# A change to a kernel

A Trainium2 kernel in raw Bass. Each change is traced through the code before it is run; then its result is given, and at the end why.

## The inputs

From the reference program:

~~~python
kernel_name = 'mk_audio_tower_d1_tok_audfeat1024_r4_675259'
~~~

The reference program's inputs, by name, type and shape:

~~~text
x: float32 [8, 750, 256]
L0_tok_W: float32 [256, 768]
L0_tok_b: float32 [256]
L0_attn_Wk: float32 [256, 256]
L0_attn_Wq: float32 [256, 256]
L0_attn_Wv: float32 [256, 256]
L0_attn_Wp: float32 [256, 256]
L0_attn_bp: float32 [256]
L0_ffn_w1: float32 [4, 256, 1024]
L0_ffn_b1: float32 [4, 1024]
L0_ffn_w2: float32 [4, 1024, 256]
L0_ffn_b2: float32 [4, 256]
L0_ffn_wr: float32 [256, 4]
L0_ffn_br: float32 [4]
~~~

## The kernel

This version passes the check below. Parts that the changes do not touch are left out, as marked.

~~~python
import numpy as np
import concourse.bass as bass
import concourse.mybir as mybir
from contextlib import ExitStack
fp32, fp32r, bf16 = mybir.dt.float32, mybir.dt.float32r, mybir.dt.bfloat16
i32, u32 = mybir.dt.int32, mybir.dt.uint32
ALU = mybir.AluOpType
ACT = mybir.ActivationFunctionType
AX = mybir.AxisListType
NB, T_IN, D = 8, 750, 256
SHIFTS = (0, 3, 6)
T = T_IN - SHIFTS[-1]
NT = 6
TT = T // NT
HALF = T // 2
NH, DH = 16, 16
NG, HG = 4, 4
KC = D // 128
EPS = 1e-5
NEG = -1.0e30
NE, TOP, H = 4, 2, 1024
NM = H // 128
DA = D + NE
XW = D + 8
CAP = NB * T + 384
BIG = 1 << 20
GATE_STEPS, PLACE_STEPS = 15, 11
assert TT * NT == T and TT <= 128 and HALF <= 512
K_PARTS = (0, 0, 0, 1, 1, 2)
Q_PARTS = (0, 1, 2, 0, 1, 0)
ROWS = DH * len(K_PARTS)
NPART = 3
MX = ([(5, h, 1, s * HALF, HALF) for h in range(HG) for s in range(2)]
      + [(4, h, 1, s * 310, 310) for h in range(HG) for s in range(2)]
      + [(i, h, 1, 0, (i + 1) * TT) for i in (3, 2) for h in range(HG)]
      + [(1, h, 2, 0, 2 * TT) for h in (0, 2)]
      + [(0, 0, 4, 0, TT)])
ST = ([[(0, h, s * HALF, HALF)] for h in range(HG) for s in range(2)]
      + [[(1, h, TT + s * 310, 310)] for h in range(HG) for s in range(2)]
      + [[(2, h, 2 * TT, 4 * TT)] for h in range(HG)]
      + [[(3, h, 3 * TT, 3 * TT), (5, h, 5 * TT, TT)] for h in range(HG)]
      + [[(4, h, 4 * TT, 2 * TT), (4, h + 1, 4 * TT, 2 * TT)] for h in (0, 2)])
NMX, NST = len(MX), len(ST)
MXB, STB = 3, 2
assert (NG * NMX) % MXB == 0 and (NG * NST) % STB == 0
PV_ORDER = (0, 1, 2, 3, 5, 4)
PV_AFTER = (8, 16, 20, 24, 24, 26)
LEAD = 12
PV_LAG = 4
def later(value):
    return not isinstance(value, int) or value > 0
def mx_events(first, last):
    for u in range(first, last):
        yield "mx", u
        g, k = divmod(u, NMX)
        if g and k in (1, 3, 4):
            yield {1: "mx_row", 3: "mx_turn", 4: "mx_neg"}[k], g - 1
def front_events():
    yield "x_load", 0
    yield "x", 0
    for i in range(NT):
        yield "tok", i
    yield "x_load", 1
    yield "x", 1
    yield "norm_scale", 0
    yield "h1_store", 0
    for n in range(4):
        yield "turn", n
    for m in range(KC):
        for n in range(4):
            yield "qk", 4 * m + n
        yield "load_stack", 2 * m
        yield "load_stack", 2 * m + 1
    yield from mx_events(0, NMX + LEAD)
def pv_events(g):
    for o in range(NT):
        yield NST * g + PV_AFTER[o] + PV_LAG, ("pv", (g, o))
    yield NST * (g + 1) + PV_LAG + 1, ("pv_copy", g)
def body_events(first, last):
    beside = {}
    def put(s, *event):
        beside.setdefault(s, []).append(event)
    for g in range(-1 if not first else 0, NG):
        for s, event in pv_events(g):
# ... lines 85 to 171 left out
        yield "scatter", i
def over_batches(eng, emit):
    emit(front_events(), 0, 0)
    for b in range(NB):
        emit(bank_in_turn(body_events(b == 0, b == NB - 1)), b, b + 1)
    emit(tail_events(), NB, NB + 1)
def attention_phase(nc, xT, tokWT, tokW, tokb, wkT, wqT, wvT, wpT, wp, bp, bcols, wr, br, wall, h1_s, qk_s, r_s, out, ws, xs, base):
    with ExitStack() as es:
        def sb(name, shape, dt=fp32):
            return es.enter_context(nc.sbuf_tensor(name, shape, dt))
        def ps(name, shape):
            return es.enter_context(nc.psum_tensor(name, shape, fp32))
        def sem(name):
            return es.enter_context(nc.semaphore(name))
        tokw = [sb(f"tokw{p}", [128, 3 * KC, DA], fp32r) for p in range(2)]
        qkvw = [sb(f"qkvw{p}", [128, 3 * KC, D], fp32r) for p in range(2)]
        projw = sb("projw", [128, KC, DA])
        tokb_row = sb("tokb_row", [TT, DA])
        bp_row = sb("bp_row", [TT, DA])
        ident = sb("ident", [128, 128])
        mask_row = sb("mask_row", [TT, T], bf16)
        unused = sb("unused", [TT, 2, 4 * TT], bf16)
        power = sb("power", [TT, NT])
        xraw = sb("xraw", [128, KC, T_IN])
        xp = [sb(f"xp{p}", [128, KC, T_IN], fp32r) for p in range(2)]
        h1 = sb("h1", [TT, NT, DA])
        stats = sb("stats", [TT, NT, 6])
        mv = sb("mv", [TT, NT, 2])
        veps = sb("veps", [TT, NT])
        rstd = sb("rstd", [TT, NT])
        xn = sb("xn", [TT, NT, D])
        xnT = [sb(f"xnT{p}", [128, KC, T], fp32r) for p in range(2)]
        parts = sb("parts", [128, 2, NPART, HALF], bf16)
        rest = sb("rest", [128, 2, HALF])
        kst = [sb(f"kst{g}", [ROWS + NPART, HG, T], bf16) for g in range(NG)]
        qst = [sb(f"qst{g}", [ROWS + NPART, HG, T], bf16) for g in range(NG)]
        vaug = sb("vaug", [TT, NT, NH, DH + 1])
        mxp = sb("mxp", [TT, 2, HG * NT, 2])
        mxg = sb("mxg", [TT, HG * NT])
        negm = sb("negm", [HG * NT, TT])
        negr = sb("negr", [HG * NT, TT])
        negp = sb("negp", [HG * NT, NPART, TT], bf16)
        prob = {0: sb("prob0", [128, HG, T]), 1: sb("prob1", [128, HG, T - TT]),
                2: sb("prob2", [TT, HG, 4 * TT]), 4: sb("prob4", [TT, HG, 2 * TT])}
        prob35 = sb("prob35", [TT, HG, 4 * TT])
        spare = sb("spare", [128, 4 * T])
        yT = spare[:, 0:2 * T].rearrange("p (c t) -> p c t", c=2)
        praw = spare[:, 2 * T:4 * T].rearrange("p (c t) -> p c t", c=2)
        sums = sb("sums", [2 * HG * NT, TT])
        invs = sb("invs", [2 * HG * NT, TT])
        invb = sb("invb", [128, T])
        res = sb("res", [TT, NT, DA])
        wr_sb = sb("wr_sb", [128, KC, NE])
        bcol = sb("bcol", [128, KC, 2])
        wr_sum = sb("wr_sum", [TT, NE])
        br_row = sb("br_row", [TT, NE])
        earlier = sb("earlier", [TT, TT], bf16)
        every = sb("every", [TT, TT], bf16)
        ones = sb("ones", [128, TT])
        before = sb("before", [TT, NE, NE])
        restart = sb("restart", [TT, NE, NT])
        wraw = sb("wraw", [128, 512])
        whi = sb("whi", [128, 512], fp32r)
        wlo = sb("wlo", [128, 512], fp32r)
        xrow = sb("xrow", [TT, NT, XW])
        stats2 = sb("stats2", [TT, NT, 6])
        mv2 = sb("mv2", [TT, NT, 2])
        veps2 = sb("veps2", [TT, NT])
        rstd2 = sb("rstd2", [TT, NT])
        logit = sb("logit", [TT, NT, NE])
# ... lines 242 to 253 left out
        place = sb("place", [TT, TOP, NT], i32)
        mxb = [ps(f"mxb{i}", [128, 512]) for i in range(MXB)]
        stb = [ps(f"stb{i}", [128, 512]) for i in range(STB)]
        pvb = ps("pvb", [128, 2, 512])
        pab = ps("pab", [128, 512])
        def sem(name):
            return es.enter_context(nc.semaphore(name))
        w_loaded, w_top, w_split = sem("w_loaded"), sem("w_top"), sem("w_split")
        rows_loaded, zeroed, consts = sem("rows_loaded"), sem("zeroed"), sem("consts")
        x_loaded, x_top, x_split = sem("x_loaded"), sem("x_top"), sem("x_split")
        tok_full, tok_evac, bn_done, aggr_done = sem("tok_full"), sem("tok_evac"), sem("bn_done"), sem("aggr_done")
# ... lines 265 to 294 left out
        def _(sp):
            sp.dma_start(tok_stage[:, :, 0:D], tokWT.rearrange("(c p) d -> p c d", p=128)).then_inc(w_loaded, 16)
            for n, w in enumerate((wkT, wqT, wvT)):
                sp.dma_start(qkv_stage[:, KC * n:KC * n + KC, :], w.rearrange("(c p) d -> p c d", p=128)).then_inc(w_loaded, 16)
            sp.dma_start(tokb_row[:, 0:D], tokb.partition_broadcast(TT)).then_inc(rows_loaded, 16)
# ... lines 300 to 306 left out
            def emit(events, b, a):
                for kind, n in events:
                    if kind == "qk":
                        sp.wait_ge(qk_low, a * 8 + n + 1)
                        for t in range(NPART):
                            sp.dma_start(qk_s[a, n // 2 % 2, 8 * (n // 4):8 * (n // 4) + 8, t, :,
                                              n % 2 * HALF:(n % 2 + 1) * HALF], parts[:, n % 2, t, :]).then_inc(parts_stored[n % 2], 16)
                    if kind in ("load_stack", "late_stack"):
                        to = a if kind == "load_stack" else b
                        for i in range(2):
                            sp.wait_ge(parts_stored[i], to * (4 * 16 * NPART) + 2 * 16 * NPART * (n // 2 + 1))
                        if later(to):
                            sp.wait_ge(st_full, to * (NG * NST) + (n + 1 - NG) * NST)
                        for at, t in enumerate(K_PARTS):
                            sp.dma_start(kst[n][DH * at:DH * at + DH, :, :],
                                         qk_s[to, 0, HG * n:HG * n + HG, t].rearrange("h r c -> r h c")).then_inc(stack_loaded[n], 16)
                        for at, r in ((0, 3), (3, 2), (5, 1)):
                            sp.dma_start(qst[n][DH * at:DH * (at + r), :, :],
                                         qk_s[to, 1, HG * n:HG * n + HG, 0:r].rearrange("h t r c -> (t r) h c")
                                         ).then_inc(stack_loaded[n], 16)
                    if kind == "fold":
                        at = b * NG + n
                        sp.wait_ge(pv_copied, at + 1)
                        if n % 2 == 0:
                            if later(at // NG):
                                sp.wait_ge(proj_full, at // NG * NT)
                            if later(at // 2):
                                sp.wait_ge(inv_ready, at // 2)
                        for h in range(HG):
                            rows = HG * (n % 2) + h
                            sp.dma_start(yT[DH * rows:DH * rows + DH, n % NG // 2, :],
                                         praw[2 * DH * h:2 * DH * h + DH, n % 2, :]).then_inc(folded[n % 2], 16)
                            sp.dma_start(sums[NT * rows:NT * rows + NT, :],
                                         praw[2 * DH * h + DH:2 * DH * h + DH + 1, n % 2, :]
                                         .rearrange("p (i q) -> p i q", i=NT)).then_inc(folded[n % 2], 16)
                    if kind == "spread_out":
                        sp.wait_ge(inv_ready, 2 * b + n + 1)
                        sp.dma_start(r_s[:, :], invs[:, :]).then_inc(inv_stored, 16)
                    if kind == "spread_in":
                        sp.wait_ge(inv_stored, 16 * (2 * b + n + 1))
                        if later(2 * b + n):
                            sp.wait_ge(scaled, 2 * b + n)
                        for h in range(2 * HG):
                            sp.dma_start(invb[DH * h:DH * h + DH, :],
                                         r_s[NT * h:NT * h + NT, :].rearrange("i q -> (i q)").partition_broadcast(DH)
                                         ).then_inc(invb_loaded, 16)
                    if kind == "mx_neg":
                        sp.wait_ge(neg_split, b * (4 * NG) + 4 * (n + 1))
                        for t in range(NPART):
                            sp.dma_start(qst[n % NG][ROWS + t:ROWS + t + 1, :, :]
                                         .rearrange("p h (i q) -> p (h i) q", i=NT), negp[:, t, :]).then_inc(negm_loaded, 16)
            over_batches(sp, emit)
            sp.wait_ge(h2_stored, NB * 16)
            sp.wait_ge(wsplit_stored, NB * 4 * 32)
        @block.gpsimd
        def _(pool):
            pool.memset(vaug[:, :, :, :], 1.0).then_inc(zeroed, 1)
            for m, v in ((ident, 0.0), (mask_row, 0.0), (power, -0.5)):
                pool.memset(m[:, :], v).then_inc(consts, 1)
            pool.wait_ge(consts, 3)
            pool.affine_select(out=ident[:, :], in_=ident[:, :], compare_op=ALU.not_equal, fill=1.0, base=0,
                               pattern=[[-1, 128]], channel_multiplier=1).then_inc(consts, 1)
            pool.affine_select(out=mask_row[:, T - TT:T], in_=mask_row[:, T - TT:T], compare_op=ALU.is_ge, fill=NEG, base=0,
                               pattern=[[-1, TT]], channel_multiplier=1).then_inc(consts, 1)
            pool.wait_ge(consts, 5)
            for g in range(NG):
                if g:
                    pool.wait_ge(consts, 5 + g)
                pool.memset(kst[g][ROWS:ROWS + NPART, :, :], 1.0).then_inc(consts, 1)
            pool.wait_ge(consts, 5 + NG)
            for m, v in ((earlier[:, :], 1.0), (every[:, :], 1.0), (ones[:, :], 1.0), (before[:, :, :], 1.0),
                         (restart[:, :, :], 1.0), (xrow[:, :, :], 0.0)):
                pool.memset(m, v).then_inc(route_consts, 1)
            for e in range(NE):
                pool.memset(base[:, e:e + 1], float(e * CAP)).then_inc(route_consts, 1)
            pool.wait_ge(route_consts, 10)
            pool.affine_select(out=earlier[:, :], in_=earlier[:, :], compare_op=ALU.is_gt, fill=0.0, base=0,
                               pattern=[[1, TT]], channel_multiplier=-1).then_inc(route_consts, 1)
            pool.affine_select(out=before[:, :, :], in_=before[:, :, :], compare_op=ALU.is_gt, fill=0.0, base=0,
                               pattern=[[1, NE], [-1, NE]], channel_multiplier=0).then_inc(route_consts, 1)
            pool.memset(restart[:, :, 0:1], 0.0).then_inc(route_consts, 1)
            pool.iota(token_id, pattern=[[TT, NT]], base=-T, channel_multiplier=1).then_inc(route_consts, 1)
            pool.wait_ge(route_consts, 14)
            def emit(events, b, a):
                for kind, n in events:
                    if kind == "x" and a + n < NB:
                        pool.wait_ge(x_loaded, (a + n + 1) * (16 * KC))
                        if a + n:
                            pool.wait_ge(tok_full, (a + n) * NT)
                        for c in range(KC):
                            pool.tensor_copy(xp[0][:, c, :], xraw[:, c, :]).then_inc(x_top, 1)
                            pool.wait_ge(x_top, (a + n) * KC + c + 1)
                            pool.tensor_tensor(xp[1][:, c, :], xraw[:, c, :], xp[0][:, c, :].bitcast(fp32),
                                               ALU.subtract).then_inc(x_split, 1)
                    if kind == "norm_scale":
                        pool.wait_ge(veps_ready, a + 1)
                        pool.tensor_tensor(rstd[:, :], veps[:, :], power[:, :], ALU.pow).then_inc(rstd_ready, 1)
                        pool.wait_ge(xn_ready, a * NT + NT)
                        if a == 0:
                            pool.wait_ge(rows_loaded, 16 * 3)
                            pool.wait_ge(extra_evac, 5)
                        pool.tensor_tensor(h1[:, :, :], h1[:, :, :],
                                           bp_row[:, :].unsqueeze(1).broadcast_to([TT, NT, DA]), ALU.add).then_inc(h1_bias, 1)
                    if kind == "norm2":
# ... lines 411 to 460 left out
        def _(act):
# ... lines 462 to 466 left out
            def emit(events, b, a):
                for kind, n in events:
                    if kind == "st":
                        g, k = divmod(n, NST)
                        j, h, q0, w = ST[k][0]
                        act.wait_ge(st_full, b * (NG * NST) + n + 1)
                        order = PV_ORDER.index(5 if j == 3 else j)
                        if later(b * (NG * NT) + (g - 1) * NT + order + 1):
                            act.wait_ge(pv_full, b * (NG * NT) + (g - 1) * NT + order + 1)
                        src = stb[n % STB][0:TT, 0:sum(c[3] for c in ST[k])]
                        if j == 4:
                            src = src.rearrange("p (h c) -> p h c", h=2)
# ... lines 479 to 481 left out
                        else:
                            dst = prob[j][0:TT, h, q0 - TT * j:q0 - TT * j + w]
                        act.activation(dst, src, ACT.Exp, scale=DH ** -0.5).then_inc(exp_done, 1)
                    if kind == "x_load" and a + n < NB:
# ... lines 486 to 506 left out
                    if kind == "wstore":
                        act.wait_ge(wlo_ready, b * 4 + n + 1)
                        for w, half in enumerate((whi, wlo)):
                            act.dma_start(ws[b, :, w, 512 * n:512 * n + 512], half[:, :].bitcast(fp32)).then_inc(wsplit_stored, 16)
                    if kind == "pv_copy":
                        at = b * NG + n
                        act.wait_ge(pv_full, (at + 1) * NT)
                        if at >= 2:
                            act.wait_ge(folded[n % 2], 16 * 2 * HG * (at // 2))
                        act.activation(praw[:, n % 2, :].rearrange("p (s c) -> p s c", s=2), pvb[:, :, 0:HALF],
                                       ACT.Copy).then_inc(pv_copied, 1)
# ... lines 518 to 520 left out
                            act.wait_ge(pv_full, b * (NG * NT))
                        act.activation(vaug[:, n, :, 0:DH], pab[0:TT, 0:D].rearrange("p (h r) -> p h r", r=DH),
                                       ACT.Copy).then_inc(v_evac, 1)
                    if kind == "turn":
                        act.wait_ge(turn_full, a * 4 + n + 1)
                        c, half = n % 2, n // 2
                        act.activation(xnT[0][:, c, half * HALF:(half + 1) * HALF], pab[:, 0:HALF], ACT.Copy).then_inc(turn_top, 1)
                    if kind == "qk":
                        act.wait_ge(qk_full, a * 8 + n + 1)
                        if later(a * 8 + n - 1):
                            act.wait_ge(parts_stored[n % 2], a * (4 * 16 * NPART) + 16 * NPART * (n // 2))
                        act.activation(parts[:, n % 2, 0, :], pab[:, 0:HALF], ACT.Copy).then_inc(qk_top, 1)
                    if kind == "count":
                        act.wait_ge(gate_step, (b - 1) * GATE_STEPS + 13)
                        if later(b - 1):
                            act.wait_ge(place_step, (b - 1) * PLACE_STEPS)
                        act.activation(tanh[:, :, :], margin[:, :, :], ACT.Tanh, scale=0.5).then_inc(tanh_ready, 1)
            over_batches(act, emit)
        @block.vector
        def _(dve):
            dve.memset(mxp[:, :, :, :], -3.0e38)
            dve.memset(pvb[:, :, :], 0.0).then_inc(pvb_clear, 1)
            dve.wait_ge(extra_full, 1)
            dve.tensor_copy(tok_stage[:, :, D:DA], pab[:, 0:24].rearrange("p (c e) -> p c e", e=NE)).then_inc(extra_evac, 1)
            dve.tensor_copy(projw[:, :, D:DA], pab[:, 24:32].rearrange("p (c e) -> p c e", e=NE)).then_inc(extra_evac, 1)
            dve.tensor_copy(tokb_row[:, D:DA], pab[0:TT, 40:44]).then_inc(extra_evac, 1)
            dve.tensor_copy(bp_row[:, D:DA], pab[0:TT, 44:48]).then_inc(extra_evac, 1)
            dve.tensor_copy(wr_sum[:, :], pab[0:TT, 48:52]).then_inc(extra_evac, 1)
            dve.wait_ge(extra_evac, 5)
            dve.wait_ge(w_top, 2)
            dve.tensor_tensor(tokw[1][:, :, :], tok_stage, tokw[0][:, :, :].bitcast(fp32), ALU.subtract).then_inc(w_split, 1)
            dve.tensor_tensor(qkvw[1][:, :, :], qkv_stage, qkvw[0][:, :, :].bitcast(fp32), ALU.subtract).then_inc(w_split, 1)
            dve.wait_ge(rows_loaded, 16 * 3)
            dve.wait_ge(extra_loaded, 16 * 5)
            dve.wait_ge(consts, 5 + NG)
            dve.wait_ge(route_consts, 14)
            def emit(events, b, a):
                for kind, n in events:
                    if kind == "tok":
                        dve.wait_ge(tok_full, a * NT + n + 1)
                        if n == 0 and later(a):
                            dve.wait_ge(h1_stored, a * 16)
                        dve.tensor_tensor(h1[:, n, :], pab[0:TT, 0:DA], tokb_row[:, :], ALU.add).then_inc(tok_evac, 1)
                        dve.wait_ge(tok_evac, a * NT + n + 1)
                        dve.bn_stats(stats[:, n, :], h1[:, n, 0:D]).then_inc(bn_done, 1)
                        if n == NT - 1:
                            dve.wait_ge(bn_done, a * NT + NT)
                            for i in range(NT):
                                dve.bn_aggr(mv[:, i, :], stats[:, i, :]).then_inc(aggr_done, 1)
                            dve.wait_ge(aggr_done, a * NT + NT)
                            dve.tensor_scalar(veps[:, :], mv[:, :, 1], EPS, None, ALU.add).then_inc(veps_ready, 1)
                    if kind == "norm_scale":
                        dve.wait_ge(rstd_ready, a + 1)
                        if later(a):
                            dve.wait_ge(turn_full, a * 4)
                        for i in range(NT):
                            dve.tensor_scalar(xn[:, i, :], h1[:, i, 0:D], mv[:, i, 0:1], rstd[:, i:i + 1],
                                              ALU.subtract, ALU.mult).then_inc(xn_ready, 1)
                    if kind == "turn":
                        dve.wait_ge(turn_top, a * 4 + n + 1)
                        c, half = n % 2, n // 2
                        dve.tensor_tensor(xnT[1][:, c, half * HALF:(half + 1) * HALF], pab[:, 0:HALF],
                                          xnT[0][:, c, half * HALF:(half + 1) * HALF].bitcast(fp32),
                                          ALU.subtract).then_inc(turn_evac, 1)
                    if kind == "qk":
                        dve.wait_ge(qk_top, a * 8 + n + 1)
                        if later(a * 8 + n - 1):
                            dve.wait_ge(qk_low, a * 8 + n - 1)
                        dve.tensor_tensor(rest[:, n % 2, :], pab[:, 0:HALF], parts[:, n % 2, 0, :],
                                          ALU.subtract).then_inc(qk_evac, 1)
                    if kind == "mx":
                        i, h, heads, k0, w = MX[n % NMX]
                        dve.wait_ge(mx_full, b * (NG * NMX) + n + 1)
                        slot = 1 if k0 else 0
                        if later(b * (NG * NMX) + n - 1):
                            dve.wait_ge(mx_red, b * (NG * NMX) + n - 1)
                        for e in range(heads):
                            src = mxb[n % MXB][0:TT, e * w:(e + 1) * w]
                            top = mxp[:, n // NMX % 2, (h + e) * NT + i, slot:slot + 1]
                            if k0 + w == (i + 1) * TT:
                                done = dve.tensor_tensor_reduce(out=unused[:, n % 2, e * w:(e + 1) * w], in0=src, in1=mask_row[:, T - w:T], scale=1.0,
                                                                scalar=-3.0e38, op0=ALU.add, op1=ALU.max, accum_out=top)
                            else:
                                done = dve.tensor_reduce(top, src, AX.X, ALU.max)
                        done.then_inc(mx_red, 1)
                    if kind == "mx_row":
                        dve.wait_ge(mx_red, b * (NG * NMX) + (n + 1) * NMX)
# ... lines 608 to 676 left out
                        with nc.allow_low_precision(reason="counts up to six"):
                            dve.tensor_reduce(rowsum[:, :], chosen[:, :, :], AX.X, ALU.add).then_inc(gate_step, 1)
                        dve.tensor_tensor_scan(upto[:, :, :].rearrange("p e i -> p (e i)"), restart[:, :, :].rearrange("p e i -> p (e i)"),
                                               chosen[:, :, :].rearrange("p e i -> p (e i)"), 0.0, ALU.mult, ALU.add
                                               ).then_inc(gate_step, 1)
                    if kind == "place":
                        g = (b - 1) * PLACE_STEPS
                        small = [TT, NT, NE]
                        slot = upto[:, :, :].rearrange("p e i -> p i e")
                        dve.wait_ge(count_full, b)
                        dve.wait_ge(gate_step, b * GATE_STEPS)
                        dve.tensor_tensor(pre[:, :], pab[0:TT, 0:NE], base[:, :], ALU.add).then_inc(place_step, 1)
                        dve.tensor_tensor(base[:, :], pab[0:TT, NE:2 * NE], base[:, :], ALU.add).then_inc(place_step, 1)
                        dve.tensor_tensor(upto[:, :, :], upto[:, :, :], chosen[:, :, :], ALU.subtract).then_inc(place_step, 1)
                        dve.wait_ge(place_step, g + 3)
                        dve.tensor_tensor(upto[:, :, :], upto[:, :, :], pre[:, :].unsqueeze(2).broadcast_to([TT, NE, NT]),
                                          ALU.add).then_inc(place_step, 1)
                        dve.wait_ge(place_step, g + 4)
                        for k in range(TOP):
                            dve.scalar_tensor_tensor(spot[k][:, :, :], rank[:, :, :], float(k), slot,
                                                     ALU.is_equal, ALU.mult).then_inc(place_step, 1)
                        dve.wait_ge(place_step, g + 6)
                        for k in range(TOP):
                            with nc.allow_low_precision(reason="whole numbers below 2**24"):
                                dve.tensor_reduce(place[:, k, :], spot[k][:, :, :], AX.X, ALU.add).then_inc(place_step, 1)
                        dve.wait_ge(tanh_ready, b)
                        dve.tensor_scalar(tanh[:, :, :], tanh[:, :, :], 0.5, 0.5, ALU.mult, ALU.add).then_inc(place_step, 1)
                        dve.wait_ge(place_step, g + 9)
                        dve.tensor_tensor(xrow[:, :, D + 1:D + 1 + NE], tanh[:, :, :], chosen[:, :, :].rearrange("p e i -> p i e"),
                                          ALU.mult).then_inc(place_step, 1)
                        dve.tensor_scalar(token_id, token_id, T, None, ALU.add).then_inc(place_step, 1)
            over_batches(dve, emit)
        @block.tensor
        def _(pe):
            pe.wait_ge(consts, 5 + NG)
            pe.wait_ge(zeroed, 1)
            pe.wait_ge(pvb_clear, 1)
            pe.wait_ge(route_consts, 14)
            pe.wait_ge(extra_loaded, 16 * 5)
            for c in range(3 * KC):
                for k in range(KC):
                    nc.tensor.matmul(pab[:, NE * c:NE * c + NE], tok_raw[:, k, 128 * c:128 * c + 128], wr_sb[:, k, :],
                                     start=(k == 0), stop=(k == KC - 1))
            for c in range(KC):
                for k in range(KC):
                    nc.tensor.matmul(pab[:, 24 + NE * c:24 + NE * c + NE], wp_rows[:, k, 128 * c:128 * c + 128], wr_sb[:, k, :],
                                     start=(k == 0), stop=(k == KC - 1))
            for n in range(3):
                for k in range(KC):
                    side = ones[:, :] if n == 2 else bcol[:, k, n:n + 1].broadcast_to([128, TT])
                    done = nc.tensor.matmul(pab[0:TT, 40 + NE * n:40 + NE * n + NE], side, wr_sb[:, k, :],
                                            start=(k == 0), stop=(k == KC - 1))
            done.then_inc(extra_full, 1)
            pe.wait_ge(w_split, 2)
            bank = {"by": (extra_evac, 5)}
            def take_bank(kind, by, value):
                if bank["by"] is not None:
                    pe.wait_ge(*bank["by"])
                bank["by"] = (by, value)
            def split_product(out, lhs, rhs):
                steps = [(c, x, w) for c in range(len(lhs[0])) for x, w in ((0, 0), (0, 1), (1, 0))]
                for n, (c, x, w) in enumerate(steps):
                    done = nc.tensor.matmul(out, lhs[x][c], rhs[w][c], start=(n == 0), stop=(n == len(steps) - 1))
                return done
            def emit(events, b, a):
                for kind, n in events:
                    if kind == "tok":
                        if n == 0:
                            pe.wait_ge(x_split, a * KC + KC)
# ... lines 746 to 749 left out
                    if kind == "turn":
# ... lines 751 to 753 left out
                        for i in range(3):
                            done = nc.tensor.transpose(pab[:, TT * i:TT * i + TT], xn[:, 3 * half + i, 128 * c:128 * c + 128],
                                                       ident[0:TT, 0:TT])
                        done.then_inc(turn_full, 1)
                    if kind == "qk":
                        m, which, half = n // 4, n // 2 % 2, n % 2
                        pe.wait_ge(turn_evac, a * 4 + 2 * half + 2)
                        take_bank("qk", qk_evac, a * 8 + n + 1)
                        split_product(pab[:, 0:HALF],
                                      [[qkvw[p][:, KC * which + c, 128 * m:128 * m + 128] for c in range(KC)] for p in range(2)],
                                      [[xnT[p][:, c, half * HALF:(half + 1) * HALF] for c in range(KC)] for p in range(2)]
                                      ).then_inc(qk_full, 1)
                    if kind == "v":
                        pe.wait_ge(turn_evac, b * 4 + 4)
                        take_bank("v", v_evac, b * NT + n + 1)
                        split_product(pab[0:TT, 0:D],
                                      [[xnT[p][:, c, TT * n:TT * n + TT] for c in range(KC)] for p in range(2)],
                                      [[qkvw[p][:, 2 * KC + c, :] for c in range(KC)] for p in range(2)]).then_inc(v_full, 1)
                    if kind == "proj":
                        if n == 0:
                            pe.wait_ge(scaled, 2 * b)
                        take_bank("proj", proj_evac, b * NT + (n + 1 - NT))
                        for c in range(KC):
                            done = nc.tensor.matmul(pab[0:TT, 0:DA], yT[:, c, TT * n:TT * n + TT], projw[:, c, :],
                                                    start=(c == 0), stop=(c == KC - 1))
                        done.then_inc(proj_full, 1)
                    if kind == "count":
                        pe.wait_ge(gate_step, (b - 1) * GATE_STEPS + 14)
                        take_bank("count", place_step, (b - 1) * PLACE_STEPS + 2)
                        nc.tensor.matmul(pab[0:TT, 0:NE], earlier[:, :], rowsum[:, :], start=True, stop=True)
                        nc.tensor.matmul(pab[0:TT, NE:2 * NE], every[:, :], rowsum[:, :], start=True, stop=True).then_inc(count_full, 1)
                    if kind == "mx":
                        g, k = divmod(n, NMX)
                        i, h, heads, k0, w = MX[k]
                        if k == 0:
                            pe.wait_ge(stack_loaded[g % NG], b * (16 * 9) + 16 * 9 * (g // NG + 1))
                        if later(b * (NG * NMX) + n + 1 - MXB):
                            pe.wait_ge(mx_red, b * (NG * NMX) + n + 1 - MXB)
                        for e in range(heads):
                            out = mxb[n % MXB][0:TT, e * w:(e + 1) * w]
                            done = nc.tensor.matmul(out, qst[g % NG][0:ROWS, h + e, TT * i:TT * i + TT],
                                                    kst[g % NG][0:ROWS, h + e, k0:k0 + w], start=True, stop=True)
                        done.then_inc(mx_full, 1)
                    if kind == "mx_turn":
                        pe.wait_ge(row_max, b * NG + n + 1)
                        take_bank("max", max_evac, b * NG + n + 1)
                        nc.tensor.transpose(pab[0:HG * NT, 0:TT], mxg[:, :], ident[0:TT, 0:TT]).then_inc(max_full, 1)
                    if kind == "st":
                        g, k = divmod(n, NST)
                        if k == 0:
                            pe.wait_ge(negm_loaded, b * (48 * NG) + 48 * (g + 1))
                        if later(b * (NG * NST) + n + 1 - STB):
                            pe.wait_ge(exp_done, b * (NG * NST) + n + 1 - STB)
                        at = 0
                        for j, h, q0, w in ST[k]:
                            out = stb[n % STB][0:TT, at:at + w]
                            done = nc.tensor.matmul(out, kst[g][:, h, TT * j:TT * j + TT], qst[g][:, h, q0:q0 + w],
                                                    start=True, stop=True)
                            at += w
                        done.then_inc(st_full, 1)
                    if kind == "pv":
                        g, o = n
                        j = PV_ORDER[o]
                        pe.wait_ge(mask_done, b * (NG * NT) + g * NT + o + 1)
                        if o == 0:
                            if g == 0:
                                pe.wait_ge(v_evac, b * NT + NT)
                            if later(b * NG + g):
                                pe.wait_ge(pv_copied, b * NG + g)
                        for s in range(2):
                            q0, q1 = max(TT * j, s * HALF), (s + 1) * HALF
                            if q0 >= q1:
                                continue
                            for h in range(HG):
                                if j in prob:
                                    p = prob[j][0:TT, h, q0 - TT * j:q1 - TT * j]
                                else:
                                    p = prob35[:, h, 0:3 * TT] if j == 3 else prob35[:, h, 3 * TT:4 * TT]
                                done = nc.tensor.matmul(pvb[2 * DH * h:2 * DH * h + DH + 1, s, q0 - s * HALF:q1 - s * HALF],
                                                        vaug[:, j, HG * (g % NG) + h, :], p, start=(j == 0),
                                                        stop=(j == (2 if s == 0 else 4)))
                        done.then_inc(pv_full, 1)
            over_batches(pe, emit)
TILE, TB = 384, 3
NTL = (TOP * NB * T + NE * (TILE - 1)) // TILE
NCH = NE * NM
BEHIND = 2
L1B, HFB, HPB, XGB = 4, 4, 4, 3
KMAX = -(-NB * T // TILE)
def expert_events():
    yield "turn", (0, 0)
# ... lines 845 to 867 left out
def expert_phase(nc, ws, xs, b1T, b2, base, out):
    with ExitStack() as es:
        def sb(name, shape, dt=fp32):
            return es.enter_context(nc.sbuf_tensor(name, shape, dt))
        def ps(name, shape):
            return es.enter_context(nc.psum_tensor(name, shape, fp32))
        def sem(name):
            return es.enter_context(nc.semaphore(name))
# ... lines 876 to 925 left out
        TABLE_STEPS = 15
        def owner_of(eng, t):
            return eng.value_load(table[0:1, NTL + t:NTL + t + 1], min_val=0, max_val=NE - 1)
        def row_ids(t):
            return [xg[:, t % XGB, i, D:D + 1].bitcast(u32) for i in range(TB)]
        @block.sync
        def _(sp):
            sp.dma_start(b1c[:, :], b1T).then_inc(small_loaded, 16)
            sp.dma_start(b2row[:, :, :], b2.partition_broadcast(128)).then_inc(small_loaded, 16)
            for m in range(NM):
                for w in range(2):
                    sp.dma_start(w2p[w][:, :, m, :].bitcast(fp32),
                                 ws[NE:2 * NE, :, w, D * m:D * m + D].rearrange("e p d -> p e d")).then_inc(w2_loaded[m], 16)
                if m == 0:
                    sp.wait_ge(table_step, TABLE_STEPS)
                    sp.wait_ge(consts2, 10)
                    for e in range(NE):
                        first = sp.value_load(table[0:1, 2 * NTL + e:2 * NTL + e + 1], min_val=0, max_val=NE * CAP - TILE)
                        sp.dma_start(xs[bass.ds(first, TILE), :].rearrange("(i p) d -> p i d", p=128),
                                     padrow[:, :, :]).then_inc(pads_stored, 16)
                    e = owner_of(sp, 0)
                    sp.dma_start(w1s[0][:, :, :, :].bitcast(fp32).rearrange("p w c d -> p (w c d)"),
                                 ws[bass.ds(e, 1)].rearrange("o p w d -> (o p) (w d)")).then_inc(w1_loaded[0], 16)
                    sp.wait_ge(pads_stored, 16 * NE)
                    for t in range(XGB - 1):
                        first = sp.value_load(table[0:1, t:t + 1], min_val=0, max_val=NE * CAP - TILE)
                        sp.dma_start(xg[:, t % XGB, :, :], xs[bass.ds(first, TILE), :].rearrange("(i p) d -> p i d", p=128)
                                     ).then_inc(xg_loaded[t % XGB], 16)
            for t in range(1, NTL):
                if t >= 2:
                    sp.wait_ge(l1_full, (t - 1) * NM)
                e = owner_of(sp, t)
                sp.dma_start(w1s[t % 2][:, :, :, :].bitcast(fp32).rearrange("p w c d -> p (w c d)"),
                             ws[bass.ds(e, 1)].rearrange("o p w d -> (o p) (w d)")).then_inc(w1_loaded[t % 2], 16)
                x = t + 1
                if XGB - 1 <= x < NTL:
                    if x >= XGB:
                        sp.wait_ge(out_stored, (x - XGB + 1) * TB * 16)
                    first = sp.value_load(table[0:1, x:x + 1], min_val=0, max_val=NE * CAP - TILE)
                    sp.dma_start(xg[:, x % XGB, :, :], xs[bass.ds(first, TILE), :].rearrange("(i p) d -> p i d", p=128)
                                 ).then_inc(xg_loaded[x % XGB], 16)
        @block.gpsimd
        def _(pool):
            pool.memset(ident2[:, :], 0.0).then_inc(consts2, 1)
            pool.memset(padrow[:, :, :], 0.0).then_inc(consts2, 1)
            pool.memset(acc[:, :, :], 0.0).then_inc(consts2, 1)
            pool.memset(one4[:, :], 1.0).then_inc(consts2, 1)
            pool.iota(ecap[:, :], pattern=[[CAP, NE]], base=0, channel_multiplier=0,
                      allow_small_or_imprecise_dtypes=True).then_inc(consts2, 1)
            pool.iota(eidx[:, :], pattern=[[1, NE]], base=0, channel_multiplier=0,
                      allow_small_or_imprecise_dtypes=True).then_inc(consts2, 1)
            pool.iota(steps[:, :], pattern=[[TILE, KMAX]], base=0, channel_multiplier=0,
                      allow_small_or_imprecise_dtypes=True).then_inc(consts2, 1)
            pool.iota(tidx[:, :], pattern=[[1, NTL]], base=0, channel_multiplier=0,
                      allow_small_or_imprecise_dtypes=True).then_inc(consts2, 1)
            pool.wait_ge(consts2, 8)
            pool.affine_select(out=ident2[:, :], in_=ident2[:, :], compare_op=ALU.not_equal, fill=1.0, base=0,
                               pattern=[[-1, 128]], channel_multiplier=1).then_inc(consts2, 1)
            pool.iota(padrow[:, :, D:D + 1].rearrange("p i o -> p (i o)").bitcast(i32), pattern=[[0, TB]], base=BIG,
                      channel_multiplier=0).then_inc(consts2, 1)
            pool.wait_ge(consts2, 10)
            rows_out = out.rearrange("b t d -> (b t) d")
            for t in range(NTL):
                pool.wait_ge(xg_loaded[t % XGB], 16 * (t // XGB + 1))
                if t:
                    pool.wait_ge(out_stored, t * TB * 16)
                for i, ids in enumerate(row_ids(t)):
                    pool.indirect_dma_start(out=acc[:, i, :], out_offset=None, in_=rows_out,
                                            in_offset=bass.IndirectOffsetOnAxis(ap=ids, axis=0),
                                            bounds_check=NB * T - 1, oob_is_err=False).then_inc(acc_loaded, 16)
                pool.wait_ge(acc_loaded, (t + 1) * TB * 16)
                pool.wait_ge(y_evac, (t + 1) * TB)
                pool.tensor_tensor(acc[:, :, :], acc[:, :, :], yo[:, :, :], ALU.add).then_inc(acc_added, 1)
                pool.wait_ge(acc_added, t + 1)
                for i, ids in enumerate(row_ids(t)):
                    pool.indirect_dma_start(out=rows_out, out_offset=bass.IndirectOffsetOnAxis(ap=ids, axis=0),
                                            in_=acc[:, i, :], in_offset=None,
                                            bounds_check=NB * T - 1, oob_is_err=False).then_inc(out_stored, 16)
            pool.wait_ge(out_stored, NTL * TB * 16)
        @block.scalar
        def _(act):
            act.wait_ge(small_loaded, 32)
            act.activation(gb1[:, :], b1c[:, :], ACT.Gelu).then_inc(gb_ready, 1)
            act.wait_ge(table_step, TABLE_STEPS)
            owners = {}
            for kind, n in expert_events():
                if kind == "l1":
                    t, m = divmod(n, NM)
                    if m == 0:
                        owners[t] = e = owner_of(act, t)
                    act.wait_ge(l1_full, n + 1)
                    if n >= HFB:
                        act.wait_ge(h_split, n + 1 - HFB)
                    act.activation(hf[:, n % HFB, :], l1b[n % L1B][:, 0:TILE], ACT.Gelu,
                                   bias=b1c[:, bass.ds(e * NM + m, 1)]).then_inc(gelu_done, 1)
                if kind == "offs":
                    act.wait_ge(gcol_ready, n + 1)
                    if n == 0:
                        act.wait_ge(c_step, 16)
                    if n >= 2:
                        act.wait_ge(y_evac, (n - 1) * TB)
                    for i in range(TB):
                        act.activation(offs[:, n % 2, i, :], dall[:, bass.ds(owners[n], 1), :], ACT.Copy,
                                       scale=gcol[:, n % 2, i:i + 1]).then_inc(offs_ready, 1)
                if kind == "turn":
                    t, c = n
                    act.wait_ge(turn2_full, t * KC + c + 1)
                    act.activation(x2T[0][:, t % 2, c, :], rb[:, 0:TILE], ACT.Copy).then_inc(turn2_top, 1)
        @block.vector
        def _(dve):
# ... lines 1036 to 1073 left out
            for kind, n in expert_events():
# ... lines 1075 to 1107 left out
                if kind == "y":
# ... lines 1109 to 1111 left out
                    for i in range(TB):
# ... lines 1113 to 1116 left out
                        dve.scalar_tensor_tensor(yo[:, i, :], yb[i][:, 0:D], gcol[:, n % 2, i:i + 1], offs[:, n % 2, i, :],
                                                 ALU.mult, ALU.add).then_inc(y_evac, 1)
        @block.tensor
        def _(pe):
            pe.wait_ge(consts2, 10)
            pe.wait_ge(table_step, TABLE_STEPS)
            owners = {}
            for kind, n in expert_events():
                if kind == "turn":
# ... lines 1126 to 1129 left out
                    for i in range(TB):
                        done = nc.tensor.transpose(rb[:, 128 * i:128 * i + 128], xg[:, t % XGB, i, 128 * c:128 * c + 128],
                                                   ident2[:, :])
                    done.then_inc(turn2_full, 1)
                if kind == "const":
                    if n == 0:
# ... lines 1136 to 1139 left out
                    for k in range(2):
                        e = 2 * n + k
                        for m in range(NM):
# ... lines 1143 to 1145 left out
                            for x, w in ((0, 0), (0, 1), (1, 0)):
                                done = nc.tensor.matmul(rb[:, D * k:D * k + D], gb1p[x][:, col].broadcast_to([128, 128]),
                                                        w2p[w][:, e, m, :], start=(m == 0 and (x, w) == (0, 0)),
                                                        stop=(m == NM - 1 and x == 1))
                    done.then_inc(c_full, 1)
                if kind == "l1":
                    t, m = divmod(n, NM)
# ... lines 1153 to 1160 left out
                    passes = [(c, x, w) for c in range(KC) for w, x in ((0, 0), (0, 1), (1, 0))]
                    for k, (c, x, w) in enumerate(passes):
                        done = nc.tensor.matmul(l1b[n % L1B][:, 0:TILE], w1s[t % 2][:, w, c, 128 * m:128 * m + 128],
                                                x2T[x][:, t % 2, c, :], start=(k == 0), stop=(k == len(passes) - 1))
                    done.then_inc(l1_full, 1)
                if kind == "l2":
                    t, m = divmod(n, NM)
# ... lines 1168 to 1170 left out
                    for i in range(TB):
                        if m == 0 and t:
                            pe.wait_ge(y_evac, (t - 1) * TB + i + 1)
                        for x, w in ((0, 0), (0, 1), (1, 0)):
                            done = nc.tensor.matmul(yb[i][:, 0:D], hp[x][:, n % HPB, 128 * i:128 * i + 128],
                                                    w2p[w][:, bass.ds(owners[t], 1), m, :], start=(m == 0 and (x, w) == (0, 0)),
                                                    stop=(m == NM - 1 and x == 1))
                        if m == NM - 1 and i < TB - 1:
                            done.then_inc(y_full, 1)
                    done.then_inc(l2_full, 1)
def program(nc, x, tok_WT, tok_W, tok_b, WkT, WqT, WvT, WpT, Wp, bp, bcols, wr, br, wall, b1T, b2, out):
    h1_s = nc.dram_tensor("h1_s", [NB, T, DA], fp32, kind="Internal").ap()
    r_s = nc.dram_tensor("r_s", [2 * HG * NT, TT], fp32, kind="Internal").ap()
    qk_s = nc.dram_tensor("qk_s", [NB, 2, NH, NPART, DH, T], bf16, kind="Internal").ap()
    ws = nc.dram_tensor("ws", [2 * NE, 128, 2, KC * H], fp32, kind="Internal").ap()
    xs = nc.dram_tensor("xs", [NE * CAP, XW], fp32, kind="Internal").ap()
    with ExitStack() as es:
        base = es.enter_context(nc.sbuf_tensor("base", [TT, NE], fp32))
        attention_phase(nc, x, tok_WT, tok_W, tok_b, WkT, WqT, WvT, WpT, Wp, bp, bcols, wr, br, wall,
                        h1_s, qk_s, r_s, out, ws, xs, base)
        expert_phase(nc, ws, xs, b1T, b2, base, out)
def kernel(x, L0_tok_W, L0_tok_b, L0_attn_Wk, L0_attn_Wq, L0_attn_Wv, L0_attn_Wp, L0_attn_bp,
# ... lines 1193 to 1207 left out
    args = [nc.dram_tensor(name, a.shape, mybir.dt.from_np(a.dtype), kind="ExternalInput").ap()
            for name, a in arrays.items()]
    out = nc.dram_tensor("out", (NB, T, D), fp32, kind="ExternalOutput").ap()
# ... lines 1211 to 1213 left out
~~~

## The check

Each version is built for the chip and then run in the instruction-level simulator with its race detector on. The run must end, and the outputs must be finite and agree with the reference within bounds. A version can fail by a data race, a semaphore race, a deadlock, NaN or inf, wrong values, a read of memory that it has not written, or a refusal by the build. The simulator fills memory that was never written with NaN and refuses most reads of bytes that still belong to an earlier tile.

## Change 1, to the kernel above

~~~diff
--- before.py
+++ after.py
@@ -47,6 +47,7 @@
 PV_AFTER = (8, 16, 20, 24, 24, 26)
 LEAD = 12
 PV_LAG = 4
+WIDE = 128
 def later(value):
     return not isinstance(value, int) or value > 0
 def mx_events(first, last):
@@ -203,8 +204,10 @@
         xnT = [sb(f"xnT{p}", [128, KC, T], fp32r) for p in range(2)]
         parts = sb("parts", [128, 2, NPART, HALF], bf16)
         rest = sb("rest", [128, 2, HALF])
-        kst = [sb(f"kst{g}", [ROWS + NPART, HG, T], bf16) for g in range(NG)]
-        qst = [sb(f"qst{g}", [ROWS + NPART, HG, T], bf16) for g in range(NG)]
+        kflat = [sb(f"kst{g}", [ROWS + NPART, HG * T + WIDE - TT], bf16) for g in range(NG)]
+        qflat = [sb(f"qst{g}", [ROWS + NPART, HG * T + WIDE - TT], bf16) for g in range(NG)]
+        kst = [k[:, 0:HG * T].rearrange("p (h t) -> p h t", h=HG) for k in kflat]
+        qst = [q[:, 0:HG * T].rearrange("p (h t) -> p h t", h=HG) for q in qflat]
         vaug = sb("vaug", [TT, NT, NH, DH + 1])
         mxp = sb("mxp", [TT, 2, HG * NT, 2])
         mxg = sb("mxg", [TT, HG * NT])
@@ -373,7 +376,10 @@
                 if g:
                     pool.wait_ge(consts, 5 + g)
                 pool.memset(kst[g][ROWS:ROWS + NPART, :, :], 1.0).then_inc(consts, 1)
-            pool.wait_ge(consts, 5 + NG)
+            for n, stack in enumerate(kflat + qflat):
+                pool.wait_ge(consts, 5 + NG + n)
+                pool.memset(stack[:, HG * T:], 0.0).then_inc(consts, 1)
+            pool.wait_ge(consts, 5 + 3 * NG)
             for m, v in ((earlier[:, :], 1.0), (every[:, :], 1.0), (ones[:, :], 1.0), (before[:, :, :], 1.0),
                          (restart[:, :, :], 1.0), (xrow[:, :, :], 0.0)):
                 pool.memset(m, v).then_inc(route_consts, 1)
@@ -552,7 +558,7 @@
             dve.tensor_tensor(qkvw[1][:, :, :], qkv_stage, qkvw[0][:, :, :].bitcast(fp32), ALU.subtract).then_inc(w_split, 1)
             dve.wait_ge(rows_loaded, 16 * 3)
             dve.wait_ge(extra_loaded, 16 * 5)
-            dve.wait_ge(consts, 5 + NG)
+            dve.wait_ge(consts, 5 + 3 * NG)
             dve.wait_ge(route_consts, 14)
             def emit(events, b, a):
                 for kind, n in events:
@@ -708,7 +714,7 @@
             over_batches(dve, emit)
         @block.tensor
         def _(pe):
-            pe.wait_ge(consts, 5 + NG)
+            pe.wait_ge(consts, 5 + 3 * NG)
             pe.wait_ge(zeroed, 1)
             pe.wait_ge(pvb_clear, 1)
             pe.wait_ge(route_consts, 14)
@@ -790,8 +796,9 @@
                         if later(b * (NG * NMX) + n + 1 - MXB):
                             pe.wait_ge(mx_red, b * (NG * NMX) + n + 1 - MXB)
                         for e in range(heads):
-                            out = mxb[n % MXB][0:TT, e * w:(e + 1) * w]
-                            done = nc.tensor.matmul(out, qst[g % NG][0:ROWS, h + e, TT * i:TT * i + TT],
+                            out = mxb[n % MXB][0:WIDE, e * w:(e + 1) * w]
+                            q0 = T * (h + e) + TT * i
+                            done = nc.tensor.matmul(out, qflat[g % NG][0:ROWS, q0:q0 + WIDE],
                                                     kst[g % NG][0:ROWS, h + e, k0:k0 + w], start=True, stop=True)
                         done.then_inc(mx_full, 1)
                     if kind == "mx_turn":
@@ -806,8 +813,9 @@
                             pe.wait_ge(exp_done, b * (NG * NST) + n + 1 - STB)
                         at = 0
                         for j, h, q0, w in ST[k]:
-                            out = stb[n % STB][0:TT, at:at + w]
-                            done = nc.tensor.matmul(out, kst[g][:, h, TT * j:TT * j + TT], qst[g][:, h, q0:q0 + w],
+                            out = stb[n % STB][0:WIDE, at:at + w]
+                            k0 = T * h + TT * j
+                            done = nc.tensor.matmul(out, kflat[g][:, k0:k0 + WIDE], qst[g][:, h, q0:q0 + w],
                                                     start=True, stop=True)
                             at += w
                         done.then_inc(st_full, 1)
~~~

### Trace

1. The hunks, in order.
 - `WIDE = 128` is a new constant.
 - `kflat`/`qflat` replace the stack tensors. Each is [99, 2976 + 4] bf16, and `kst`/`qst` become [99, 4, 744] views of columns 0..2975.
 - The Pool engine gets eight memsets of columns 2976..2979, each with a `consts` increment, and its wait becomes `5 + 3 * NG`.
 - The `consts` waits in the vector and tensor blocks also become `5 + 3 * NG`.
 - The mx matmul has a stationary operand of 128 columns of `qflat` rows 0..95, with output `mxb[...][0:128, ...]`.
 - The st matmul has a stationary operand of 128 columns of `kflat`, 99 rows, with output `stb[...][0:128, ...]`.

2. The constants are T = 750 - 6 = 744, TT = 124, HG*T = 2976, ROWS = 16*6 = 96 and ROWS + NPART = 99. The pad is 4 columns, 8 bytes per partition. Eight tensors grow by 64 bytes in all, or 256 if each were rounded up to 32 bytes. The growth is small and some allocations (lines 242 to 253) are left out, so no total is formed. A size of 5960 bytes is a multiple of 4, so a following fp32 tensor packed right behind stays element aligned.

3. Do the views still serve every old user? `kst[n][DH * at:DH * at + DH, :, :]` selects 16 partitions, 4 heads with step 744 and 744 columns. Partition motion stays in dim 0. The `mx_neg` destination is rearranged `"p h (i q) -> p (h i) q"` with i = 6: the head step is 744 = 6*124, so h and i merge into one dim of 24 with step 124. This is valid because the pad sits after all four heads, not between them. `yT` is built from `spare` by the same kind of slice and rearrange and is sliced again afterwards, so the form is usable. The views close.

4. The `consts` count, by hand. Three memsets give 3. Two affine selects give 5. The kst memsets for g = 0..3 give 9, with waits of 6, 7 and 8 between them. In the new loop, n = 0 waits for 9 and raises to 10. At n = 4 (the first `qflat`) it waits for 13 and raises to 14. At n = 7 it waits for 16 and raises to 17. The last wait is 5 + 12 = 17, exactly the total. Each wait follows all increments issued so far, so nothing can block and no different increments can meet one wait. A reader that waited for 9 in an omitted line would still be met by the same nine increments, since the tenth is issued only after Pool has seen 9.

5. Is the new memset legal? `stack[:, HG * T:]` is [99, 4] bf16 in SBUF from partition 0, at byte offset 5952, which is even. GpSimd may write SBUF. Its bytes are disjoint from `kst[g][ROWS:ROWS + NPART, :, :]`, which ends at column 2975, and from the stack loads, which write through the views only. The Trainium skill (GPSIMD Engine Reference) warns that consecutive Pool instructions are no barrier between Q7 cores. Here no Pool instruction reads another's pad, and waits stand between them anyway.

6. The mx read bounds, `q0 = T * (h + e) + TT * i`.
 - First unit: MX[0] = (5, 0, 1, 0, 372) gives q0 = 620 and columns 620..747. The last four are head 1's first columns.
 - Middle, i = 3, h = 2: q0 = 1488 + 372 = 1860, columns 1860..1987, inside head 2.
 - Extreme, i = 5, h = 3: q0 = 2232 + 620 = 2852, columns 2852..2979, the last column of the tensor. Four of them are pad.
 - The last unit, (0, 0, 4, 0, 124), has e = 3: q0 = 2232, columns to 2359.
 All are in bounds.

7. Who wrote those bytes? Rows 0..95 of all four heads come from the stack DMAs. Per group these are 6 for kst and 3 for qst, 9 * 16 = 144, and `pe.wait_ge(stack_loaded[g % NG], ... 16 * 9 ...)` waits for all nine before k = 0. So the neighbouring head's columns have landed. The pad is covered by `pe.wait_ge(consts, 5 + 3 * NG)`.

8. Can the `mx_neg` DMA race with the wider mx read? It writes partitions 96..98 of `qst`, while the mx operand is `[0:ROWS, ...]`, partitions 0..95. They are disjoint. Reuse is guarded by the loader's `sp.wait_ge(st_full, ...)`: for batch 1, n = 0 it is NG*NST + (1 - NG)*NST = NST, so group 0 of batch 0 has finished its st work. The extra columns belong to the same buffer as the old reads. Group 0's mx matmuls precede its st matmuls on PE, since st needs the maxima via `negm_loaded`. The Trainium skill (TensorE) states that matmuls complete in program order, so that count covers the wide reads too.

9. The st read: k0 = 744h + 124j.
 - (0, 0, ...) reads columns 0..127.
 - (2, 1, ...) reads 992..1119.
 - The second part of a pair with j = 4, h = 3 reads 2728..2855.
 - (5, 3, 620, 124) reads 2852..2979, again ending on the pad.
 Rows 96..98 are ones in columns 0..2975 from the kst memsets and zero in the pad. Rows 0..95 are loaded. The pad memset covers all 99 rows. The moving `qst[g][:, h, q0:q0 + w]` is still 99 rows, and its maxima rows are gated by `negm_loaded`. The contraction size is 99 on both sides.

10. Matmul legality and PSUM. A stationary operand of 128 columns is the array's full width, and output widths do not change: 372, 310, up to 496, and 4*124 = 496, all at most 512 fp32 in one bank. M = 124 already touched all four quadrants; M = 128 touches the same four, so bits cleared by `start=True` cover the same region. Several heads in one bank are single complete products on disjoint columns, so clearing bits loses no partial sum.

11. Are PSUM rows 124..127 consumed? DVE takes `mxb[n % MXB][0:TT, ...]` and ACT takes `stb[n % STB][0:TT, ...]`. Both drop the extra rows. Output row r depends only on stationary column r, so rows 0..123 keep their values. Rewriting a bank still waits on `mx_red` at n + 1 - 3 or `exp_done` at n + 1 - 2, so the extra rows bring no bank conflict.

12. Name clashes: the st body sets `k0`, but the mx branch unpacks its own from `MX[k]` each time. The mx body sets `q0`, while st and pv assign theirs before use. `bank_in_turn`, `body_events` and the stage tensors are partly unseen. The stages shown as operands are not built from the 99-row stacks in any printed line, so nothing printed ties them to this change.

13. Weighing: no fault follows from the printed lines. The riskiest access is the 128-column read at 2852..2979, closed by the pad memsets behind `pe.wait_ge(consts, 5 + 3 * NG)` and, for neighbouring heads, by the full count of 144 on `stack_loaded`. The forecast is that the version passes, with small residual doubt over unseen allocations.

Verdict before the run: it passes the check (chance of passing: 93 in 100).

### Result

The version passed the check. It also gave the right result on a Trainium2 chip.

## Why change 1 passed

A near version failed with a data race:

~~~text
RaceCondition: Serialization hazard (Pool instruction with Q7 core 0 writing SBUF partitions 96-111 then Pool instruction with Q7 core 6 writing SBUF partitions 96-111): the earlier instruction is Pool instruction #15 and engine Pool is only synchronized with Pool instructions through #14 when the current instruction issues; two Q7 cores both reading, or both writing, the same 16 SBUF partitions at the same time can corrupt data and hang the Pool engine (seen on trn2 hardware). Make the Pool engine wait for the earlier instruction's completion before it issues the current one.
Earlier instruction:
[cut]
~~~

From that version to this one:

~~~diff
--- before.py
+++ after.py
@@ -377,5 +377,6 @@
                     pool.wait_ge(consts, 5 + g)
                 pool.memset(kst[g][ROWS:ROWS + NPART, :, :], 1.0).then_inc(consts, 1)
-            for stack in kflat + qflat:
+            for n, stack in enumerate(kflat + qflat):
+                pool.wait_ge(consts, 5 + NG + n)
                 pool.memset(stack[:, HG * T:], 0.0).then_inc(consts, 1)
             pool.wait_ge(consts, 5 + 3 * NG)
~~~

The easiest place to break is the handover on Pool from `pool.memset(kst[g][ROWS:ROWS + NPART, :, :], 1.0)` to `pool.memset(stack[:, HG * T:], 0.0)`. The bytes differ, columns 0..2975 against 2976..2979, but byte disjointness is not the rule. By the message, two Q7 cores must not write the same 16 SBUF partitions at the same time. Cores are counted from the operand's start partition: the first memset starts at 96, so core 0 serves 96..98; the second starts at 0 and covers 99 partitions, so core 6 serves them.

The near version has no wait there. Its message names exactly this pair, core 0 then core 6 on 96-111. Instruction #15 is likely the g = 3 memset, since earlier ones are covered by the waits for 6, 7 and 8.

Here `pool.wait_ge(consts, 5 + NG + n)` at n = 0 demands 9, the total after the fourth kst memset. The later waits, 10 to 16, separate memsets that all start at partition 0 and map cores alike, so this hazard does not need them; a version with only the first wait was not run. In the kernel before the change, `pool.wait_ge(consts, 5 + NG)` stood between the kst memsets and the memsets from partition 0. The version also gave the right result on the chip.

The trace in hindsight. The forecast was right. Step 4 did the deciding count: n = 0 waits for 9, which is 5 + 4, and the last wait is 17, which is 5 + 12. Step 5 saw that "waits stand between them anyway", but it tested only overlapping bytes and reads of another instruction's output. It did not ask which core serves partitions 96..98 in each memset, so the hazard was closed without being named. Step 13 put the main risk on the read at 2852..2979 instead.

Step 12 rested partly on left-out lines, as it said, and step 2 formed no total; the successful build settles the space doubt.

To carry over. When Pool compute instructions with different start partitions are added next to each other, map Q7 cores from each operand's start partition and check for a completion wait wherever different cores both write, or both read, the same 16 SBUF partitions, even if the bytes are disjoint.
